# Macaron transformer block: MoE feed-forward, causal attention, MoE feed-forward

A Trainium2 kernel in raw Bass, and a series of changes to it. Each change is traced through the code, then its result is given.

The kernel runs a half-weighted mixture-of-experts feed-forward, causal multi-head attention with a normed residual, and a second half-weighted feed-forward, with one instruction stream per engine. In each `ffn` the PE fills `H_BANK` in `up`, the scalar engine applies GELU into `hid`, the PE fills `Y_BANK` in `down`, and the DVE adds the gated result into `acc`; the middle steps run in a `Fori` per engine. Attention is a software pipeline over heads, in which each `period` projects head c + 3, finds row maxima for head c + 2, exponentiates head c and applies values for head c − 1. The `w1`, `wq`, `wk` and `wv` weights and the activations they multiply are split into f16 high and low parts, and Pool copies `qs` into `qm` and masks the diagonal chunks of `probs`. Semaphores with running totals, computed in the loops by `cnt` or `pair_cnt` from the loop value and the step, order the work between engines.

## The inputs

The reference program's inputs, by name, type and shape:

~~~text
L0_attn_x: float32 [2, 1024, 128]
L0_attn_Wq: float32 [16, 128, 64]
L0_attn_Wk: float32 [16, 128, 64]
L0_attn_Wv: float32 [16, 128, 64]
L0_attn_Wo: float32 [1024, 128]
L0_attn_gamma: float32 [128]
L0_attn_beta: float32 [128]
L0_ffn_shared_w1: float32 [512, 128]
L0_ffn_shared_b1: float32 [512]
L0_ffn_shared_w2: float32 [128, 512]
L0_ffn_shared_b2: float32 [128]
L0_ffn_router_w: float32 [8, 128]
L0_ffn_router_b: float32 [8]
L0_ffn_spec_w1: float32 [8, 512, 128]
L0_ffn_spec_b1: float32 [8, 512]
L0_ffn_spec_w2: float32 [8, 128, 512]
L0_ffn_spec_b2: float32 [8, 128]
~~~

## The kernel

This version passes the check below.

~~~python
import concourse.bass as bass
from concourse import mybir
from contextlib import ExitStack
def macaron_block_kernel(nc, x, w1s, w1e, w2s, w2e, b1s, b1e, b2s, b2e, rw, rb, wq, wk, wv, wo, gamma, beta, out):
    f32, f16, bf16 = mybir.dt.float32, mybir.dt.float16, mybir.dt.bfloat16
    ALU, ACT, AX = mybir.AluOpType, mybir.ActivationFunctionType, mybir.AxisListType
    P = 128
    D = x.shape[2]
    NT = x.shape[1]
    S = 1024
    NB = NT * P // S
    QT = S // P
    E = wq.shape[2]
    NH = wq.shape[1]
    NEX = w1e.shape[1] + 1
    F = w1e.shape[2]
    FC = F // P
    TB = 4
    NBLK = NT // TB
    BLK = TB * P
    EPS, EPS_Y = 1e-5, 1e-3
    W1_UP = 64.0
    WA_UP = 16.0
    M_UP = 64.0
    NEG = -1e30
    SCALE = float(E) ** -0.5
    NHEADS = NB * NH
    VW = E + 1
    PAIRS = NH * E // P
    KCH = [(j, P * j, 512 - P * j) for j in range(4)] + [(j, 512, 512) for j in range(4)] + \
          [(j, P * j, S - P * j) for j in range(4, QT)]
    NCH = len(KCH)
    POFF = [sum(c[2] for c in KCH[:k]) for k in range(NCH)]
    PW = sum(c[2] for c in KCH)
    KIDX = {(j, 0 if q0 < 512 else 1): k for k, (j, q0, n) in enumerate(KCH)}
    DIAG = [k for k, (j, q0, n) in enumerate(KCH) if q0 == P * j]
    QCH = [(i, 0, P * (i + 1)) for i in range(4)] + \
          [c for i in range(4, QT) for c in ((i, 0, 512), (i, 512, P * (i + 1) - 512))]
    assert len(QCH) == NCH
    BLOCKS = [(i, j) for i in range(QT) for j in range(i + 1)]
    BPS = len(BLOCKS) // NCH
    PROJ_SLOTS = {3: 0, 5: 1, 7: 2, 9: 3}
    T_SLOTS = {1: 0, 3: 1}
    WO_SLOTS = {5: 0, 7: 1}
    V_SLOT = 10
    ctx = ExitStack()
    with ctx:
        def sb(name, shape, dt=f32):
            return ctx.enter_context(nc.sbuf_tensor(name, shape, dt))
        def sem(name):
            return ctx.enter_context(nc.semaphore(name))
        bank = [ctx.enter_context(nc.psum_tensor(f"bank{i}", [P, 512], f32)) for i in range(8)]
        res = sb("res", [P, NT, D])
        acc = sb("acc", [P, NT, D])
        xn = sb("xn", [P, NT, D])
        xh = sb("xh", [P, NT * P], f16)
        xl = sb("xl", [P, NT * P], f16)
        stats = sb("stats", [P, NT, 6])
        mv = sb("mv", [P, NT, 2])
        veps = sb("veps", [P, NT])
        sd = sb("sd", [P, NT])
        rstd = sb("rstd", [P, NT])
        w1h = sb("w1h", [P, NEX * F], f16)
        w1l = sb("w1l", [P, NEX * F], f16)
        w2 = sb("w2", [P, NEX, FC, D])
        b1 = sb("b1", [P, NEX * FC])
        b2 = sb("b2", [NEX, D])
        rw_sb = sb("rw_sb", [P, NEX - 1])
        rb_sb = sb("rb_sb", [P, NEX - 1])
        wqk_h = sb("wqk_h", [P, 2 * NH * 2 * E], f16)
        wqk_l = sb("wqk_l", [P, 2 * NH * 2 * E], f16)
        wqk_h5, wqk_l5 = (w[:, :].rearrange("p (i h r e) -> p i h r e", i=2, h=NH, r=2) for w in (wqk_h, wqk_l))
        wv_h = sb("wv_h", [P, NH * E], f16)
        wv_l = sb("wv_l", [P, NH * E], f16)
        wo_sb = sb("wo_sb", [P, PAIRS, D])
        gam = sb("gam", [P, D])
        bet = sb("bet", [P, D])
        identf = sb("identf", [P, P])
        identh = sb("identh", [P, P], f16)
        identb = sb("identb", [P, P], bf16)
        tri = sb("tri", [P, P], bf16)
        rev = sb("rev", [P, NEX - 1])
        lg = sb("lg", [P, NT, NEX - 1])
        lg2 = sb("lg2", [P, NT, NEX - 1])
        pr = sb("pr", [P, NT, NEX - 1])
        rk = sb("rk", [P, NT, NEX - 1])
        sel = [sb(f"sel{i}", [P, NT, NEX - 1]) for i in range(2)]
        top = [sb(f"top{i}", [P, NT]) for i in range(2)]
        first = sb("first", [P, NT])
        comb = sb("comb", [P, NT, NEX])
        probs = [sb(f"probs{i}", [P, PW]) for i in range(2)]
        qsks = sb("qsks", [P, 8 * S], f16)
        qs = [qsks[:, i * S:(i + 1) * S] for i in range(4)]
        ks = [qsks[:, (4 + i) * S:(5 + i) * S] for i in range(4)]
        qms = sb("qms", [E + 2, 4 * S], f16)
        qm = [qms[:, i * S:(i + 1) * S] for i in range(4)]
        km = [sb(f"km{i}", [E + 2, S], f16) for i in range(4)]
        vals = [sb(f"vals{i}", [P, QT, VW]) for i in range(4)]
        hpair = [sb(f"hpair{i}", [P, QT, 2 * E]) for i in range(NB)]
        hpT = [sb(f"hpT{i}", [P, BLK]) for i in range(2)]
        stage = probs[0][:, 0:NEX * F]
        xT = probs[1][:, 0:NT * P]
        hid = [qsks[:, :].bitcast(f32)[:, i * FC * BLK:(i + 1) * FC * BLK].rearrange("p (c n) -> p c n", c=FC)
               for i in range(2)]
        combT = qms[:, :].bitcast(f32)[0:NEX, :]
        mpart = sb("mpart", [P, QT, 2])
        negm = sb("negm", [P, QT])
        mhl = sb("mhl", [P, 2 * QT], f16)
        mrows = sb("mrows", [2 * QT, P], f16)
        rsum = sb("rsum", [P, 2, TB])
        S_BANK, A_BANK, O_BANK, J_BANK, V_BANK = bank[0:2], bank[2:4], bank[4:6], bank[6], bank[7]
        H_BANK, Y_BANK, R_BANK, T_BANK = bank[0:4], bank[4:6], bank[6], bank[6:8]
        x_in, rw_in, w1_in, w2_in, b_in, wa_in, wo_in = (sem(n) for n in
            ("x_in", "rw_in", "w1_in", "w2_in", "b_in", "wa_in", "wo_in"))
        w1s_in, out_done = sem("w1s_in"), sem("out_done")
        const_ready, whi_ready, wlo_ready = sem("const_ready"), sem("whi_ready"), sem("wlo_ready")
        zeroed = sem("zeroed")
        var_ready, sd_ready, xn_ready = sem("var_ready"), sem("sd_ready"), sem("xn_ready")
        xT_psum, xT_ready, xh_ready, xl_ready = sem("xT_psum"), sem("xT_ready"), sem("xh_ready"), sem("xl_ready")
        lg_psum, lgm_ready, pr_ready, comb_ready = sem("lg_psum"), sem("lgm_ready"), sem("pr_ready"), sem("comb_ready")
        h_psum, hid_ready, y_psum, acc_ready = sem("h_psum"), sem("hid_ready"), sem("y_psum"), sem("acc_ready")
        cT_psum, cT_ready, b2_psum, b2_added, res_ready = (sem(n) for n in
            ("cT_psum", "cT_ready", "b2_psum", "b2_added", "res_ready"))
        v_psum, v_ready = sem("v_psum"), sem("v_ready")
        proj_done, hi_ready, lo_ready, qm_ready = sem("proj_done"), sem("hi_ready"), sem("lo_ready"), sem("qm_ready")
        aux_done, max_done, mhl_ready, mT_psum, mrows_ready, mrow_in = (sem(n) for n in
            ("aux_done", "max_done", "mhl_ready", "mT_psum", "mrows_ready", "mrow_in"))
        main_done, exp_done, mask_done, pv_done, norm_done = (sem(n) for n in
            ("main_done", "exp_done", "mask_done", "pv_done", "norm_done"))
        hT_psum, hT_ready, wo_psum, y_ready = sem("hT_psum"), sem("hT_ready"), sem("wo_psum"), sem("y_ready")
        dve_step, pool_step = sem("dve_step"), sem("pool_step")
        def head_of(it, c):
            return it * 2 + c // 2 if it is not None else c // 2
        def cnt(per, it, c, plus=0):
            return per * c + plus if it is None else it * (4 * per) + (per * c + plus)
        def wait_count(eng, s, v):
            if not isinstance(v, int) or v > 0:
                eng.wait_ge(s, v)
        def pair_cnt(per, it, c, plus=0):
            done = 2 * (c // 4) + (c % 2)
            return per * done + plus if it is None else it * (2 * per) + (per * done + plus)
        def ends_pair(n, it, c):
            return live(n, it, c) and n % 4 >= 2
        def live(n, it, c):
            return it is not None or 0 <= n < NHEADS
        FIRST = 2
        LAST = FIRST + (NHEADS - 3 - FIRST) // 4 * 4 - 1
        def run_periods(eng, period):
            for t in range(-3, FIRST):
                period(None, t)
            with eng.Fori(0, (LAST + 1 - FIRST) // 4) as it:
                for c in range(FIRST, FIRST + 4):
                    period(it, c)
            for t in range(LAST + 1, NHEADS + 2):
                period(None, t)
        block = ctx.enter_context(nc.Block())
        @block.sync
        def _(sp):
            sp.dma_start(res[:, :, :], x).then_inc(x_in, 16)
            sp.dma_start(rw_sb[:, :], rw).then_inc(rw_in, 16)
            sp.dma_start(rb_sb[:, :], rb.partition_broadcast(P)).then_inc(rw_in, 16)
            sp.dma_start(stage[:, 0:F], w1s).then_inc(w1s_in, 16)
            sp.dma_start(stage[:, F:], w1e.rearrange("p e f -> p (e f)")).then_inc(w1_in, 16)
            sp.dma_start(b1[:, 0:FC], b1s).then_inc(b_in, 16)
            sp.dma_start(b1[:, FC:], b1e.rearrange("p e f -> p (e f)")).then_inc(b_in, 16)
            sp.dma_start(b2[0:1, :], b2s).then_inc(b_in, 16)
            sp.dma_start(b2[1:NEX, :], b2e).then_inc(b_in, 16)
            sp.dma_start(w2[:, 0], w2s).then_inc(w2_in, 16)
            sp.dma_start(w2[:, 1:], w2e).then_inc(w2_in, 16)
            sp.dma_start(gam[:, :], gamma.partition_broadcast(P)).then_inc(wo_in, 16)
            sp.dma_start(bet[:, :], beta.partition_broadcast(P)).then_inc(wo_in, 16)
            sp.dma_start(wo_sb[:, :, :], wo).then_inc(wo_in, 16)
            sp.wait_ge(whi_ready, NEX)
            sp.wait_ge(wlo_ready, NEX)
            for i, w in enumerate((wq, wk, wv)):
                sp.dma_start(stage[:, i * NH * E:(i + 1) * NH * E], w.rearrange("p h e -> p (h e)")).then_inc(wa_in, 16)
            def period(it, c):
                if live(c + 1, it, c):
                    sp.wait_ge(mrows_ready, cnt(1, it, c, 2))
                    sp.dma_start(qm[(c + 1) % 4][E:E + 2, :].rearrange("r (i q) -> r i q", i=QT),
                                 mrows[:, :]).then_inc(mrow_in, 16)
            run_periods(sp, period)
            for g in range(NBLK):
                sp.wait_ge(res_ready, 2 * NBLK + g + 1)
                sp.dma_start(out[:, TB * g:TB * (g + 1), :], res[:, TB * g:TB * (g + 1), :]).then_inc(out_done, 16)
            sp.wait_ge(out_done, 16 * NBLK)
        @block.gpsimd
        def _(pool):
            steps = [0]
            def link(ins):
                steps[0] += 1
                ins.then_inc(pool_step, 1)
                pool.wait_ge(pool_step, steps[0])
            for t in (identf, identh, identb):
                link(nc.gpsimd.memset(t[:, :], 0.0))
                link(nc.gpsimd.affine_select(out=t[:, :], in_=t[:, :], compare_op=ALU.not_equal, fill=1.0, base=0,
                                             pattern=[[-1, P]], channel_multiplier=1))
            link(nc.gpsimd.memset(tri[:, :], 0.0))
            link(nc.gpsimd.affine_select(out=tri[:, :], in_=tri[:, :], compare_op=ALU.is_ge, fill=NEG, base=0,
                                         pattern=[[-1, P]], channel_multiplier=1))
            for e in range(NEX - 1):
                link(nc.gpsimd.memset(rev[:, e:e + 1], float(NEX - 1 - e)))
            for i in range(4):
                link(nc.gpsimd.memset(km[i][E:E + 2, :], M_UP))
            nc.gpsimd.memset(mpart[:, :, :], -3e38)
            nc.gpsimd.memset(comb[:, :, 0:1], 1.0)
            for i in range(4):
                nc.gpsimd.memset(vals[i][:, :, E:VW], 1.0)
            nc.gpsimd.memset(acc[:, :, :], 0.0).then_inc(const_ready, 1)
            def period(it, c):
                for k in DIAG:
                    if k == 8 and live(c + 3, it, c):
                        pool.wait_ge(hi_ready, cnt(4, it, c, 14))
                        if live(c, it, c):
                            pool.wait_ge(mask_done, cnt(8, it, c, 4))
                        wait_count(pool, main_done, cnt(NCH, it, c, 0))
                        pool.nop(nofuse=True)
                        nc.gpsimd.tensor_copy(qm[(c + 3) % 4][0:E, :], qs[(c + 3) % 4][0:E, :]).then_inc(qm_ready, 1)
                    if live(c, it, c):
                        if k in (0, 8):
                            v = cnt(1, it, c, 3 if k == 0 else 4)
                            pool.wait_ge(qm_ready, min(v, NHEADS) if it is None else v)
                        pool.wait_ge(exp_done, cnt(NCH, it, c, k + 1))
                        pool.nop(nofuse=True)
                        d = probs[c % 2][:, POFF[k]:POFF[k] + P]
                        nc.gpsimd.affine_select(out=d, in_=d, compare_op=ALU.is_ge, fill=0.0, base=0,
                                                pattern=[[1, P]], channel_multiplier=-1).then_inc(mask_done, 1)
            run_periods(pool, period)
            pool.wait_ge(xn_ready, 3 * NT)
            nc.gpsimd.memset(acc[:, :, :], 0.0).then_inc(zeroed, 1)
        @block.scalar
        def _(act):
            def root(u):
                act.wait_ge(var_ready, u + 1)
                nc.scalar.activation(sd[:, :], veps[:, :], ACT.Sqrt).then_inc(sd_ready, 1)
            def evacuate_transposes(v):
                for g in range(NBLK):
                    act.wait_ge(xT_psum, v * NBLK + g + 1)
                    nc.scalar.copy(xT[:, g * BLK:(g + 1) * BLK], T_BANK[g % 2][:, :]).then_inc(xT_ready, 1)
                    nc.scalar.copy(xh[:, g * BLK:(g + 1) * BLK], T_BANK[g % 2][:, :]).then_inc(xh_ready, 1)
            def ffn(f):
                act.wait_ge(lgm_ready, f + 1)
                nc.scalar.activation(pr[:, :, :], pr[:, :, :], ACT.Exp).then_inc(pr_ready, 1)
                def gelu_step(it, c):
                    e = c // NBLK if it is None else it + c // NBLK
                    for j in range(FC):
                        act.wait_ge(h_psum, cnt(FC, it, c, f * NEX * NBLK * FC + j + 1))
                        wait_count(act, y_psum, cnt(TB, it, c, TB * (f * NEX * NBLK - 1)))
                        act.nop(nofuse=True)
                        nc.scalar.activation(hid[c % 2][:, j, :], H_BANK[j][:, :], ACT.Gelu_apprx_tanh,
                                             bias=b1[:, bass.ds(e * FC + j, 1)],
                                             scale=1.0 / W1_UP).then_inc(hid_ready, 1)
                if f == 0:
                    act.wait_ge(b_in, 64)
                for s in range(2):
                    gelu_step(None, s)
                with act.Fori(0, NEX - 1) as it:
                    for c in range(2, 2 + NBLK):
                        gelu_step(it, c)
                for s in range(NBLK * (NEX - 1) + 2, NBLK * NEX):
                    gelu_step(None, s)
                for g in range(NBLK):
                    act.wait_ge(cT_psum, f * NBLK + g + 1)
                    nc.scalar.copy(combT[:, g * BLK:(g + 1) * BLK], T_BANK[g % 2][0:NEX, :]).then_inc(cT_ready, 1)
            for e in range(NEX):
                act.wait_ge(w1s_in if e == 0 else w1_in, 16)
                nc.scalar.mul(w1h[:, e * F:(e + 1) * F], stage[:, e * F:(e + 1) * F], W1_UP).then_inc(whi_ready, 1)
                if e == 0:
                    root(0)
                    evacuate_transposes(0)
            act.wait_ge(wa_in, 48)
            for i in range(2):
                for r in range(2):
                    src = stage[:, i * NH * E:(i + 1) * NH * E].rearrange("p (h e) -> p h e", e=E)
                    nc.scalar.mul(wqk_h5[:, i, :, r, :], src, WA_UP).then_inc(whi_ready, 1)
            nc.scalar.mul(wv_h[:, :], stage[:, 2 * NH * E:3 * NH * E], WA_UP).then_inc(whi_ready, 1)
            ffn(0)
            root(1)
            evacuate_transposes(1)
            def period(it, c):
                for k in range(NCH):
                    if live(c, it, c):
                        j, q0, n = KCH[k]
                        act.wait_ge(main_done, cnt(NCH, it, c, k + 1))
                        if k == 0:
                            wait_count(act, pv_done, cnt(2, it, c, -2))
                            wait_count(act, mask_done, cnt(8, it, c, -8))
                        nc.scalar.activation(probs[c % 2][:, POFF[k]:POFF[k] + n], S_BANK[k % 2][:, 0:n], ACT.Exp,
                                             scale=SCALE).then_inc(exp_done, 1)
                    if k == 2 and live(c + 1, it, c):
                        act.wait_ge(mT_psum, cnt(1, it, c, 2))
                        wait_count(act, mrow_in, cnt(16, it, c, 16))
                        nc.scalar.copy(mrows[:, :], J_BANK[:, :].bitcast(f16)[0:2 * QT, 0:P]).then_inc(mrows_ready, 1)
                    if k - 1 in PROJ_SLOTS and live(c + 3, it, c):
                        g = PROJ_SLOTS[k - 1]
                        act.wait_ge(proj_done, cnt(4, it, c, 12 + g + 1))
                        dst = (qs if g < 2 else ks)[(c + 3) % 4]
                        nc.scalar.mul(dst[:, 512 * (g % 2):512 * (g % 2) + 512], J_BANK[:, :],
                                      1.0 / WA_UP).then_inc(hi_ready, 1)
                    if k in T_SLOTS and ends_pair(c - 2, it, c):
                        q = T_SLOTS[k]
                        act.wait_ge(hT_psum, pair_cnt(2, it, c - 2, q + 1))
                        wait_count(act, wo_psum, pair_cnt(2, it, c - 2, 0))
                        nc.scalar.copy(hpT[q][:, :], V_BANK[:, :]).then_inc(hT_ready, 1)
                    if k == V_SLOT and live(c + 1, it, c):
                        act.wait_ge(v_psum, cnt(1, it, c, 2))
                        nc.scalar.mul(vals[(c + 1) % 4][:, :, 0:E], V_BANK[:, :].rearrange("p (t e) -> p t e", e=E),
                                      1.0 / WA_UP).then_inc(v_ready, 1)
            run_periods(act, period)
            root(2)
            root(3)
            evacuate_transposes(2)
            ffn(1)
        @block.vector
        def _(dve):
            steps = [0]
            def link(ins):
                steps[0] += 1
                ins.then_inc(dve_step, 1)
                dve.wait_ge(dve_step, steps[0])
            def norm(u, src, eps):
                for t in range(NT):
                    last = nc.vector.bn_stats(stats[:, t, :], src[:, t, :])
                link(last)
                for t in range(NT):
                    last = nc.vector.bn_aggr(mv[:, t, :], stats[:, t, :])
                link(last)
                nc.vector.tensor_scalar(veps[:, :], mv[:, :, 1], eps, None, ALU.add).then_inc(var_ready, 1)
                dve.wait_ge(sd_ready, u + 1)
                link(nc.vector.reciprocal(rstd[:, :], sd[:, :]))
                for t in range(NT):
                    nc.vector.tensor_scalar(xn[:, t, :], src[:, t, :], mv[:, t, 0:1], rstd[:, t:t + 1],
                                            ALU.subtract, ALU.mult).then_inc(xn_ready, 1)
            def low_parts(v):
                for g in range(NBLK):
                    dve.wait_ge(xh_ready, v * NBLK + g + 1)
                    cols = slice(g * BLK, (g + 1) * BLK)
                    nc.vector.tensor_tensor(xl[:, cols], xT[:, cols], xh[:, cols], ALU.subtract).then_inc(xl_ready, 1)
            def over(t):
                return t[:, :].unsqueeze(2).to_broadcast([P, NT, NEX - 1])
            def pick(i, src):
                link(nc.vector.tensor_reduce(top[i][:, :], src, AX.X, ALU.max))
                link(nc.vector.tensor_tensor(rk[:, :, :], src, over(top[i]), ALU.is_equal))
                rv = rev[:, :].unsqueeze(1).to_broadcast([P, NT, NEX - 1])
                link(nc.vector.tensor_tensor(rk[:, :, :], rk[:, :, :], rv, ALU.mult))
                link(nc.vector.tensor_reduce(first[:, :], rk[:, :, :], AX.X, ALU.max))
                link(nc.vector.tensor_tensor(sel[i][:, :, :], rk[:, :, :], over(first), ALU.is_equal))
            def router(f):
                dve.wait_ge(lg_psum, f + 1)
                rbv = rb_sb[:, :].unsqueeze(1).to_broadcast([P, NT, NEX - 1])
                link(nc.vector.tensor_tensor(lg[:, :, :], R_BANK[:, 0:NT * (NEX - 1)].rearrange("p (t e) -> p t e", t=NT),
                                             rbv, ALU.add))
                pick(0, lg[:, :, :])
                nc.vector.tensor_tensor(pr[:, :, :], lg[:, :, :], over(top[0]), ALU.subtract).then_inc(lgm_ready, 1)
                link(nc.vector.scalar_tensor_tensor(lg2[:, :, :].rearrange("p t e -> p (t e)"),
                                                    sel[0][:, :, :].rearrange("p t e -> p (t e)"), NEG,
                                                    lg[:, :, :].rearrange("p t e -> p (t e)"), ALU.mult, ALU.add))
                pick(1, lg2[:, :, :])
                link(nc.vector.tensor_tensor(sel[0][:, :, :], sel[0][:, :, :], sel[1][:, :, :], ALU.add))
                dve.wait_ge(pr_ready, f + 1)
                link(nc.vector.tensor_tensor(lg2[:, :, :], pr[:, :, :], sel[0][:, :, :], ALU.mult))
                link(nc.vector.tensor_reduce(first[:, :], lg2[:, :, :], AX.X, ALU.add))
                link(nc.vector.reciprocal(top[1][:, :], first[:, :]))
                nc.vector.tensor_tensor(comb[:, :, 1:NEX], lg2[:, :, :], over(top[1]), ALU.mult).then_inc(comb_ready, 1)
            def ffn(f):
                router(f)
                dve.wait_ge(comb_ready, f + 1)
                base = f * NEX * NBLK
                def combine_step(it, c):
                    e = c // NBLK if it is None else it + c // NBLK
                    for j in range(TB):
                        t = TB * (c % NBLK) + j
                        if j == 0:
                            dve.wait_ge(y_psum, cnt(TB, it, c, TB * (base + 1)))
                        if c >= NBLK:
                            dve.wait_ge(acc_ready, cnt(TB, it, c, TB * base + j + 1 - TB * NBLK))
                        nc.vector.scalar_tensor_tensor(acc[:, t, :], Y_BANK[c % 2][:, j * P:(j + 1) * P],
                                                       comb[:, t, bass.ds(e, 1)], acc[:, t, :],
                                                       ALU.mult, ALU.add).then_inc(acc_ready, 1)
                if f == 1:
                    dve.wait_ge(zeroed, 1)
                for s in range(NBLK):
                    combine_step(None, s)
                with dve.Fori(0, NEX - 1) as it:
                    for c in range(NBLK, 2 * NBLK):
                        combine_step(it, c)
                dve.wait_ge(acc_ready, TB * (base + NEX * NBLK))
                for g in range(NBLK):
                    dve.wait_ge(b2_psum, f * NBLK + g + 1)
                    av = acc[:, TB * g:TB * (g + 1), :].rearrange("p t d -> p (t d)")
                    rv = res[:, TB * g:TB * (g + 1), :].rearrange("p t d -> p (t d)")
                    ins = nc.vector.tensor_tensor(av, H_BANK[g][:, :], av, ALU.add)
                    ins.then_inc(b2_added, 1)
                    dve.wait_ge(b2_added, f * NBLK + g + 1)
                    ins = nc.vector.scalar_tensor_tensor(rv, av, 0.5, rv, ALU.mult, ALU.add)
                    ins.then_inc(res_ready, 1)
                dve.wait_ge(res_ready, (2 * f + 1) * NBLK)
            dve.wait_ge(const_ready, 1)
            dve.wait_ge(x_in, 16)
            norm(0, res, EPS)
            def split_w1(e):
                dve.wait_ge(whi_ready, e + 1)
                cols = slice(e * F, (e + 1) * F)
                nc.vector.scalar_tensor_tensor(w1l[:, cols], stage[:, cols], W1_UP, w1h[:, cols],
                                               ALU.mult, ALU.subtract).then_inc(wlo_ready, 1)
            split_w1(0)
            low_parts(0)
            dve.wait_ge(rw_in, 32)
            for e in range(1, NEX):
                split_w1(e)
            for i in range(2):
                for r in range(2):
                    dve.wait_ge(whi_ready, NEX + 2 * i + r + 1)
                    src = stage[:, i * NH * E:(i + 1) * NH * E].rearrange("p (h e) -> p h e", e=E)
                    nc.vector.scalar_tensor_tensor(wqk_l5[:, i, :, r, :], src, WA_UP, wqk_h5[:, i, :, r, :],
                                                   ALU.mult, ALU.subtract).then_inc(wlo_ready, 1)
            dve.wait_ge(whi_ready, NEX + 5)
            nc.vector.scalar_tensor_tensor(wv_l[:, :], stage[:, 2 * NH * E:3 * NH * E], WA_UP, wv_h[:, :],
                                           ALU.mult, ALU.subtract).then_inc(wlo_ready, 1)
            ffn(0)
            norm(1, res, EPS)
            low_parts(1)
            dve.wait_ge(xn_ready, 2 * NT)
            link(nc.vector.tensor_copy(acc[:, :, :], xn[:, :, :]))
            def period(it, c):
                for k in range(NCH):
                    if live(c + 2, it, c):
                        i, k0, n = QCH[k]
                        dve.wait_ge(aux_done, cnt(NCH, it, c, 2 * NCH + k + 1))
                        if k == 0:
                            wait_count(dve, mhl_ready, cnt(3, it, c, 4))
                        nc.vector.tensor_reduce(mpart[:, i, k0 // 512:k0 // 512 + 1], A_BANK[k % 2][:, 0:n], AX.X,
                                                ALU.max).then_inc(max_done, 1)
                    if k - 1 in PROJ_SLOTS and live(c + 3, it, c):
                        g = PROJ_SLOTS[k - 1]
                        b = (c + 3) % 4
                        cols = slice(512 * (g % 2), 512 * (g % 2) + 512)
                        dve.wait_ge(hi_ready, cnt(4, it, c, 12 + g + 1))
                        if g < 2:
                            nc.vector.scalar_tensor_tensor(qs[b][E:P, cols], J_BANK[E:P, :], 1.0 / WA_UP, qs[b][E:P, cols],
                                                           ALU.mult, ALU.subtract).then_inc(lo_ready, 1)
                        else:
                            nc.vector.scalar_tensor_tensor(km[b][0:E, cols], J_BANK[0:E, :], 1.0 / WA_UP, ks[b][0:E, cols],
                                                           ALU.mult, ALU.subtract).then_inc(lo_ready, 1)
                    if k in (4, 11) and live(c - 1, it, c):
                        q = k // 11
                        dve.wait_ge(pv_done, cnt(2, it, c, -2 + q + 1))
                        o = O_BANK[q][:, 0:TB * VW].rearrange("p (i e) -> p i e", e=VW)
                        nc.vector.reciprocal(rsum[:, q, :], o[:, :, E]).then_inc(norm_done, 1)
                        dve.wait_ge(norm_done, cnt(4, it, c, -4 + 2 * q + 1))
                        half = slice(E * ((c - 1) // 2 % 2), E * ((c - 1) // 2 % 2) + E)
                        nc.vector.tensor_tensor(hpair[(c - 1) % 2][:, TB * q:TB * (q + 1), half], o[:, :, 0:E],
                                                rsum[:, q, :].unsqueeze(2).to_broadcast([P, TB, E]),
                                                ALU.mult).then_inc(norm_done, 1)
                    if k in WO_SLOTS and ends_pair(c - 2, it, c):
                        q = WO_SLOTS[k]
                        dve.wait_ge(wo_psum, pair_cnt(2, it, c - 2, q + 1))
                        wait_count(dve, y_ready, pair_cnt(2, it, c - 2, q))
                        t0 = QT * (c % 2) + TB * q
                        yv = acc[:, t0:t0 + TB, :].rearrange("p t d -> p (t d)")
                        nc.vector.tensor_tensor(yv, V_BANK[:, :], yv, ALU.add).then_inc(y_ready, 1)
                if live(c + 2, it, c):
                    dve.wait_ge(max_done, cnt(NCH, it, c, 3 * NCH))
                    wait_count(dve, mT_psum, cnt(1, it, c, 2))
                    nc.vector.tensor_reduce(negm[:, :], mpart[:, :, :], AX.X, ALU.max, negate=True).then_inc(mhl_ready, 1)
                    dve.wait_ge(mhl_ready, cnt(3, it, c, 7))
                    nc.vector.tensor_scalar(mhl[:, 0:QT], negm[:, :], 1.0 / M_UP, None, ALU.mult).then_inc(mhl_ready, 1)
                    dve.wait_ge(mhl_ready, cnt(3, it, c, 8))
                    nc.vector.scalar_tensor_tensor(mhl[:, QT:2 * QT], negm[:, :], 1.0 / M_UP, mhl[:, 0:QT],
                                                   ALU.mult, ALU.subtract).then_inc(mhl_ready, 1)
            run_periods(dve, period)
            dve.wait_ge(y_ready, 2 * NHEADS // 2)
            norm(2, acc, EPS_Y)
            dve.wait_ge(xn_ready, 3 * NT)
            dve.wait_ge(wo_in, 48)
            for t in range(NT):
                last = nc.vector.tensor_tensor(xn[:, t, :], xn[:, t, :], gam[:, :], ALU.mult)
            link(last)
            for t in range(NT):
                last = nc.vector.tensor_tensor(xn[:, t, :], xn[:, t, :], bet[:, :], ALU.add)
            link(last)
            for t in range(NT):
                last = nc.vector.tensor_tensor(res[:, t, :], res[:, t, :], xn[:, t, :], ALU.add)
                if t % TB == TB - 1:
                    last.then_inc(res_ready, 1)
            dve.wait_ge(res_ready, 2 * NBLK)
            norm(3, res, EPS)
            low_parts(2)
            ffn(1)
        @block.tensor
        def _(pe):
            def transposes(v, u):
                for g in range(NBLK):
                    if g >= 2:
                        pe.wait_ge(xh_ready, v * NBLK + g - 1)
                    for j in range(TB):
                        t = TB * g + j
                        pe.wait_ge(xn_ready, u * NT + t + 1)
                        last = nc.tensor.transpose(T_BANK[g % 2][:, j * P:(j + 1) * P], xn[:, t, :], identf[:, :])
                    last.then_inc(xT_psum, 1)
            def ffn(f, v):
                base = f * NEX * NBLK
                pe.wait_ge(xT_ready, (v + 1) * NBLK)
                pe.wait_ge(xh_ready, (v + 1) * NBLK)
                for t in range(NT):
                    last = nc.tensor.matmul(R_BANK[:, t * (NEX - 1):(t + 1) * (NEX - 1)], xT[:, t * P:(t + 1) * P],
                                            rw_sb[:, :], start=True, stop=True)
                last.then_inc(lg_psum, 1)
                def up(it, c, j):
                    e = c // NBLK if it is None else it + c // NBLK
                    wait_count(pe, hid_ready, cnt(FC, it, c, FC * (base - 1) + j + 1))
                    tok = slice((c % NBLK) * BLK, (c % NBLK + 1) * BLK)
                    wcol = bass.ds(e * F + j * P, P)
                    nc.tensor.matmul(H_BANK[j][:, :], w1h[:, wcol], xh[:, tok], start=True, stop=False)
                    nc.tensor.matmul(H_BANK[j][:, :], w1h[:, wcol], xl[:, tok], start=False, stop=False)
                    nc.tensor.matmul(H_BANK[j][:, :], w1l[:, wcol], xh[:, tok], start=False,
                                     stop=True).then_inc(h_psum, 1)
                def down(it, c, j):
                    e = c // NBLK if it is None else it + c // NBLK
                    if j == 0:
                        wait_count(pe, acc_ready, cnt(TB, it, c, TB * (base - 1)))
                        pe.wait_ge(hid_ready, cnt(FC, it, c, FC * (base + 1)))
                    for k in range(FC):
                        last = nc.tensor.matmul(Y_BANK[c % 2][:, j * P:(j + 1) * P], hid[c % 2][:, k, j * P:(j + 1) * P],
                                                w2[:, bass.ds(e, 1), k, :], start=(k == 0), stop=(k == FC - 1))
                    last.then_inc(y_psum, 1)
                pe.wait_ge(xl_ready, (v + 1) * NBLK)
                if f == 0:
                    pe.wait_ge(wlo_ready, NEX)
                    pe.wait_ge(w2_in, 32)
                for j in range(FC):
                    up(None, 0, j)
                for j in range(FC):
                    up(None, 1, j)
                    down(None, 0, j)
                with pe.Fori(0, NEX - 1) as it:
                    for c in range(2, 2 + NBLK):
                        for j in range(FC):
                            up(it, c, j)
                            down(it, c - 1, j)
                for s in range(NBLK * (NEX - 1) + 2, NBLK * NEX):
                    for j in range(FC):
                        up(None, s, j)
                        down(None, s - 1, j)
                for j in range(TB):
                    down(None, NBLK * NEX - 1, j)
                pe.wait_ge(comb_ready, f + 1)
                if f == 0:
                    pe.wait_ge(b_in, 64)
                for g in range(NBLK):
                    if g >= 2:
                        pe.wait_ge(cT_ready, f * NBLK + g - 1)
                    for j in range(TB):
                        last = nc.tensor.transpose(T_BANK[g % 2][0:NEX, j * P:(j + 1) * P], comb[:, TB * g + j, :], identf[:, :])
                    last.then_inc(cT_psum, 1)
                pe.wait_ge(hid_ready, FC * (base + NEX * NBLK))
                for g in range(NBLK):
                    pe.wait_ge(cT_ready, f * NBLK + g + 1)
                    for j in range(TB):
                        t = TB * g + j
                        last = nc.tensor.matmul(H_BANK[g][:, j * P:(j + 1) * P], combT[:, t * P:(t + 1) * P], b2[:, :],
                                                start=True, stop=True)
                    last.then_inc(b2_psum, 1)
            pe.wait_ge(const_ready, 1)
            pe.wait_ge(rw_in, 32)
            transposes(0, 0)
            ffn(0, 0)
            transposes(1, 1)
            pe.wait_ge(xl_ready, 2 * NBLK)
            pe.wait_ge(wlo_ready, NEX + 5)
            pe.wait_ge(b2_added, NBLK)
            pe.wait_ge(wo_in, 48)
            def period(it, c):
                m = c - 1
                waited = set()
                for k in range(NCH):
                    if live(c, it, c):
                        j, q0, n = KCH[k]
                        b = c % 4
                        if k == 0:
                            pe.wait_ge(lo_ready, cnt(4, it, c, 4))
                            pe.wait_ge(qm_ready, cnt(1, it, c, 1))
                            pe.wait_ge(mrow_in, cnt(16, it, c, 16))
                        wait_count(pe, exp_done, cnt(NCH, it, c, k - 1))
                        dst, keys = S_BANK[k % 2][:, 0:n], slice(j * P, (j + 1) * P)
                        nc.tensor.matmul(dst, ks[b][:, keys], qs[b][:, q0:q0 + n], start=True, stop=False)
                        nc.tensor.matmul(dst, km[b][:, keys], qm[b][:, q0:q0 + n], start=False,
                                         stop=True).then_inc(main_done, 1)
                    if live(c + 2, it, c):
                        i, k0, n = QCH[k]
                        b = (c + 2) % 4
                        if k == 0:
                            pe.wait_ge(lo_ready, cnt(4, it, c, 12))
                        wait_count(pe, max_done, cnt(NCH, it, c, 2 * NCH + k - 1))
                        diag = k0 + n == P * (i + 1)
                        last = nc.tensor.matmul(A_BANK[k % 2][:, 0:n], qs[b][:, i * P:(i + 1) * P], ks[b][:, k0:k0 + n],
                                                start=True, stop=not diag)
                        if diag:
                            last = nc.tensor.matmul(A_BANK[k % 2][:, n - P:n], identb[:, :], tri[:, :],
                                                    start=False, stop=True)
                        last.then_inc(aux_done, 1)
                    if k == 1 and live(c + 1, it, c):
                        v = cnt(4, it, c, 12)
                        pe.wait_ge(lo_ready, min(v, 4 * NHEADS) if it is None else v)
                        pe.wait_ge(mhl_ready, cnt(3, it, c, 6))
                        nc.tensor.transpose(J_BANK[:, :].bitcast(f16)[0:2 * QT, 0:P], mhl[:, :],
                                            identh[:, :]).then_inc(mT_psum, 1)
                    if k in PROJ_SLOTS and live(c + 3, it, c):
                        g = PROJ_SLOTS[k]
                        wait_count(pe, lo_ready, cnt(4, it, c, 12 + g))
                        if g == 0:
                            wait_count(pe, mrows_ready, cnt(1, it, c, 2))
                        wcol = bass.ds(head_of(it, c + 3) * P + (g // 2) * NH * P, P)
                        t0 = ((c + 3) % 2) * S + 512 * (g % 2)
                        nc.tensor.matmul(J_BANK[:, :], wqk_h[:, wcol], xh[:, t0:t0 + 512], start=True, stop=False)
                        nc.tensor.matmul(J_BANK[:, :], wqk_h[:, wcol], xl[:, t0:t0 + 512], start=False, stop=False)
                        nc.tensor.matmul(J_BANK[:, :], wqk_l[:, wcol], xh[:, t0:t0 + 512], start=False,
                                         stop=True).then_inc(proj_done, 1)
                    if k in T_SLOTS and ends_pair(c - 2, it, c):
                        q = T_SLOTS[k]
                        if q == 0:
                            pe.wait_ge(norm_done, cnt(4, it, c, -4))
                            v = cnt(1, it, c, 1)
                            pe.wait_ge(v_ready, min(v, NHEADS) if it is None else v)
                        else:
                            pe.wait_ge(hT_ready, pair_cnt(2, it, c - 2, 1))
                        for j in range(TB):
                            last = nc.tensor.transpose(V_BANK[:, j * P:(j + 1) * P], hpair[c % 2][:, TB * q + j, :],
                                                       identf[:, :])
                        last.then_inc(hT_psum, 1)
                    if k in WO_SLOTS and ends_pair(c - 2, it, c):
                        q = WO_SLOTS[k]
                        pe.wait_ge(hT_ready, pair_cnt(2, it, c - 2, 2))
                        if q == 1:
                            pe.wait_ge(y_ready, pair_cnt(2, it, c - 2, 1))
                        pair = (c - 2) // 4 if it is None else it + (c - 2) // 4
                        for j in range(TB):
                            last = nc.tensor.matmul(V_BANK[:, j * P:(j + 1) * P], hpT[q][:, j * P:(j + 1) * P],
                                                    wo_sb[:, bass.ds(pair, 1), :], start=True, stop=True)
                        last.then_inc(wo_psum, 1)
                    if k == V_SLOT and live(c + 1, it, c):
                        if ends_pair(c - 2, it, c):
                            pe.wait_ge(y_ready, pair_cnt(2, it, c - 2, 2))
                        wait_count(pe, v_ready, cnt(1, it, c, 1))
                        wv = bass.ds(head_of(it, c + 1) * E, E)
                        for j in range(QT):
                            tok = slice(((c + 1) % 2) * S + j * P, ((c + 1) % 2) * S + (j + 1) * P)
                            dst = V_BANK[:, j * E:(j + 1) * E]
                            nc.tensor.matmul(dst, xh[:, tok], wv_h[:, wv], start=True, stop=False)
                            nc.tensor.matmul(dst, xh[:, tok], wv_l[:, wv], start=False, stop=False)
                            last = nc.tensor.matmul(dst, xl[:, tok], wv_h[:, wv], start=False, stop=True)
                        last.then_inc(v_psum, 1)
                    if live(m, it, c):
                        for i, j in BLOCKS[BPS * k:BPS * (k + 1)]:
                            q = i // TB
                            if (i, j) == (0, 0):
                                pe.wait_ge(v_ready, cnt(1, it, c, 0))
                            if j == 0 and i % TB == 0:
                                wait_count(pe, norm_done, cnt(4, it, c, -8 + 2 * q + 2))
                            ch = KIDX[(j, q)]
                            if i == j:
                                pe.wait_ge(mask_done, cnt(8, it, c, -8 + i + 1))
                            elif ch not in waited:
                                pe.wait_ge(exp_done, cnt(NCH, it, c, -NCH + ch + 1))
                            waited.add(ch)
                            p0 = POFF[ch] + i * P - KCH[ch][1]
                            last = nc.tensor.matmul(O_BANK[q][:, (i % TB) * VW:(i % TB + 1) * VW],
                                                    probs[m % 2][:, p0:p0 + P],
                                                    vals[m % 4][:, j, :],
                                                    start=(j == 0), stop=(j == i))
                            if i == j and i % TB == TB - 1:
                                last.then_inc(pv_done, 1)
            run_periods(pe, period)
            transposes(2, 3)
            ffn(1, 2)
def kernel(L0_attn_x, L0_attn_Wq, L0_attn_Wk, L0_attn_Wv, L0_attn_Wo, L0_attn_gamma, L0_attn_beta,
           L0_ffn_shared_w1, L0_ffn_shared_b1, L0_ffn_shared_w2, L0_ffn_shared_b2, L0_ffn_router_w, L0_ffn_router_b,
           L0_ffn_spec_w1, L0_ffn_spec_b1, L0_ffn_spec_w2, L0_ffn_spec_b2):
    import numpy as np
    import concourse.bacc as bacc
    from concourse.bass_utils import run_bass_kernel_spmd
    P = 128
    B, S, D = L0_attn_x.shape
    NEX, F, _ = L0_ffn_spec_w1.shape
    NT, FC = B * S // P, F // P
    laid = {
        "x": L0_attn_x.reshape(NT, P, D).transpose(1, 0, 2),
        "w1s": L0_ffn_shared_w1.T,
        "w1e": L0_ffn_spec_w1.transpose(2, 0, 1),
        "w2s": L0_ffn_shared_w2.T.reshape(FC, P, D).transpose(1, 0, 2),
        "w2e": L0_ffn_spec_w2.transpose(2, 0, 1).reshape(FC, P, NEX, D).transpose(1, 2, 0, 3),
        "b1s": L0_ffn_shared_b1.reshape(FC, P).T,
        "b1e": L0_ffn_spec_b1.reshape(NEX, FC, P).transpose(2, 0, 1),
        "b2s": L0_ffn_shared_b2.reshape(1, D),
        "b2e": L0_ffn_spec_b2,
        "rw": L0_ffn_router_w.T,
        "rb": L0_ffn_router_b,
        "wq": L0_attn_Wq.transpose(1, 0, 2),
        "wk": L0_attn_Wk.transpose(1, 0, 2),
        "wv": L0_attn_Wv.transpose(1, 0, 2),
        "wo": L0_attn_Wo.reshape(-1, P, D).transpose(1, 0, 2),
        "gamma": L0_attn_gamma,
        "beta": L0_attn_beta,
    }
    nc = bacc.Bacc("TRN2", target_bir_lowering=False, num_devices=1)
    arrays = {n: np.ascontiguousarray(a) for n, a in laid.items()}
    args = [nc.dram_tensor(n, a.shape, mybir.dt.from_np(a.dtype), kind="ExternalInput").ap() for n, a in arrays.items()]
    out = nc.dram_tensor("out", (P, NT, D), mybir.dt.float32, kind="ExternalOutput").ap()
    macaron_block_kernel(nc, *args, out)
    r = run_bass_kernel_spmd(nc, [arrays], core_ids=[0])
    y = r.results[0]["out"]
    return y.transpose(1, 0, 2).reshape(B, S, D)
~~~

## The check

Each version is built for the chip and then run in the instruction-level simulator with its race detector on. The run must end, and the outputs must be finite and agree with the reference within bounds. A version can fail by a data race (a PSUM bank conflict among them), a semaphore race, a deadlock, NaN or inf, wrong values, a read of memory that it has not written, or a refusal by the build. The simulator fills memory that was never written with NaN and refuses most reads of bytes that still belong to an earlier tile.

## Change 1, to the kernel above

~~~diff
--- before.py
+++ after.py
@@ -370,8 +370,7 @@
                     e = c // NBLK if it is None else it + c // NBLK
                     for j in range(TB):
                         t = TB * (c % NBLK) + j
-                        if j == 0:
-                            dve.wait_ge(y_psum, cnt(TB, it, c, TB * (base + 1)))
+                        dve.wait_ge(y_psum, cnt(TB, it, c, TB * base + j + 1))
                         if c >= NBLK:
                             dve.wait_ge(acc_ready, cnt(TB, it, c, TB * base + j + 1 - TB * NBLK))
                         nc.vector.scalar_tensor_tensor(acc[:, t, :], Y_BANK[c % 2][:, j * P:(j + 1) * P],
~~~

The DVE `combine_step` now waits on `y_psum` before every slice `j`, for a count of `cnt(TB, it, c, TB * base + j + 1)`, instead of once per step for all `TB` slices. Two things are to be checked: whether the DVE read of a `Y_BANK[c % 2]` slice never overlaps a PE write to that bank, and whether each `y_psum` count is reached only after `down` has finished that slice.

`Y_BANK` is `bank[4:6]`, and one bank is `[P, 512]` in f32, so the four slices of a step share one 2 KiB bank on all 128 partitions. In `down` the PE ends each slice with `last.then_inc(y_psum, 1)`. Its only wait for the DVE, on `acc_ready`, stands under `if j == 0`, so slices 1 to 3 follow with nothing holding them back from the DVE.

Take step 0 with `base` 0. The DVE's wait for slice 0 asks for 1, which `down(None, 0, 0)` supplies. The DVE may then read columns 0 to 127 of `bank[4]` while the PE goes on to `down(None, 0, 1)` and `down(None, 0, 2)`, writing columns 128 to 383 of the same bank. The `up` calls between wait on `hid_ready`, a scalar-engine count. The Trainium skill's PSUM page forbids two engines on one bank and quadrant at once, whatever the bytes.

Each count itself is right: slice j of step c is increment 4(`base` + c) + j + 1. It proves the slice finished, not the bank free, so the read races the PE's writes.

Verdict: it fails with a data race.

Result: the version failed with a data race.

~~~text
PsumBankConflict: PSUM bank conflict (core 0): DVE READ(bank4) and the earlier PE WRITE(bank4) both use PSUM bank 4, partitions 0-31, and nothing orders them: the earlier instruction is PE instruction #64 and engine DVE is only synchronized with PE instructions through #51. Two engines may not access one 2048-byte PSUM bank within the same 32-partition quadrant at the same time, reads included and whether or not their bytes overlap (here partitions 0-127 on PE and 0-127 on DVE): the bank is one single-ported RAM per partition and the hardware does not arbitrate. On trn2 the NEFF runs to completion and NRT reports TRAINIUM_NC_ERROR_TYPE_PSUM_COLLISION (NRT_EXEC_COMPLETED_WITH_ERR, code 1004), a colliding read can return corrupted data and a colliding Activation or DVE write is mostly dropped; measured for every pairing of a PE write, an Activation read or write and a DVE read or write in one block, clean across quadrants and across banks. Order the two with a semaphore wait, or put them on different banks. (neuron-cc's scheduler fences such pairs, in a pass concourse does not run; Tile serializes the accesses to each PSUM bank.)
[cut]
~~~

## Change 2, to the kernel above

~~~diff
--- before.py
+++ after.py
@@ -112,7 +112,7 @@
         H_BANK, Y_BANK, R_BANK, T_BANK = bank[0:4], bank[4:6], bank[6], bank[6:8]
         x_in, rw_in, w1_in, w2_in, b_in, wa_in, wo_in = (sem(n) for n in
             ("x_in", "rw_in", "w1_in", "w2_in", "b_in", "wa_in", "wo_in"))
-        w1s_in, out_done = sem("w1s_in"), sem("out_done")
+        out_done = sem("out_done")
         const_ready, whi_ready, wlo_ready = sem("const_ready"), sem("whi_ready"), sem("wlo_ready")
         zeroed = sem("zeroed")
         var_ready, sd_ready, xn_ready = sem("var_ready"), sem("sd_ready"), sem("xn_ready")
@@ -159,7 +159,7 @@
             sp.dma_start(res[:, :, :], x).then_inc(x_in, 16)
             sp.dma_start(rw_sb[:, :], rw).then_inc(rw_in, 16)
             sp.dma_start(rb_sb[:, :], rb.partition_broadcast(P)).then_inc(rw_in, 16)
-            sp.dma_start(stage[:, 0:F], w1s).then_inc(w1s_in, 16)
+            sp.dma_start(stage[:, 0:F], w1s).then_inc(w1_in, 16)
             sp.dma_start(stage[:, F:], w1e.rearrange("p e f -> p (e f)")).then_inc(w1_in, 16)
             sp.dma_start(b1[:, 0:FC], b1s).then_inc(b_in, 16)
             sp.dma_start(b1[:, FC:], b1e.rearrange("p e f -> p (e f)")).then_inc(b_in, 16)
@@ -263,7 +263,7 @@
                     act.wait_ge(cT_psum, f * NBLK + g + 1)
                     nc.scalar.copy(combT[:, g * BLK:(g + 1) * BLK], T_BANK[g % 2][0:NEX, :]).then_inc(cT_ready, 1)
             for e in range(NEX):
-                act.wait_ge(w1s_in if e == 0 else w1_in, 16)
+                act.wait_ge(w1_in, 16 if e == 0 else 32)
                 nc.scalar.mul(w1h[:, e * F:(e + 1) * F], stage[:, e * F:(e + 1) * F], W1_UP).then_inc(whi_ready, 1)
                 if e == 0:
                     root(0)
~~~

The change drops `w1s_in`, lets both loads into `stage` increment `w1_in`, and has the scalar engine wait for 16 before expert 0 and 32 before the others. Two things are to be checked: whether `w1_in` at 16 means that all of `stage[:, 0:F]` has landed, and whether `split_w1`, waiting only on `whi_ready`, reads `stage` after its data has landed.

The sync engine issues the load into `stage[:, 0:F]` and then the load into `stage[:, F:]` with no wait between, and both carry `.then_inc(w1_in, 16)`. Each spans 128 partitions, so each runs on 16 DMA engines, and every engine adds 1 when its own share has landed.

The Trainium skill's DMA page says that two transfers in flight on one semaphore can fill each other's count. Eight engines that have finished both loads make 16 while the other eight have not finished the first. `act.wait_ge(w1_in, 16 if e == 0 else 32)` at `e == 0` then passes on increments of either load, and `nc.scalar.mul` reads parts of `stage[:, 0:F]` that have not landed.

`split_w1(e)` reads `stage` behind `whi_ready` e + 1, which the scalar `mul` of that expert supplies. For `e` from 1 on, that `mul` follows 32, the full total of both loads, so its data is there. For expert 0 the DVE inherits the ambiguous wait. The fault is met first at the scalar engine's wait: a semaphore race.

Verdict: it fails with a semaphore race.

Result: the version failed with a semaphore race.

~~~text
SemaphoreRace: Activation (I-655) waits for semaphore $102 w1_in >= 16, which can be met by SP (I-55) (incremented it to 16) and also by SP (I-56) (incremented it to 32): on hardware the wait may pass after either.
~~~

## Change 3, to the kernel above

~~~diff
--- before.py
+++ after.py
@@ -246,7 +246,6 @@
                     for j in range(FC):
                         act.wait_ge(h_psum, cnt(FC, it, c, f * NEX * NBLK * FC + j + 1))
                         wait_count(act, y_psum, cnt(TB, it, c, TB * (f * NEX * NBLK - 1)))
-                        act.nop(nofuse=True)
                         nc.scalar.activation(hid[c % 2][:, j, :], H_BANK[j][:, :], ACT.Gelu_apprx_tanh,
                                              bias=b1[:, bass.ds(e * FC + j, 1)],
                                              scale=1.0 / W1_UP).then_inc(hid_ready, 1)
~~~

The change removes the `nop(nofuse=True)` that stood between the two waits and the activation in `gelu_step`. Two things are to be checked: whether `hid[c % 2][:, j, :]` is written only after the `y_psum` wait has passed, and whether the activation inside the `Fori` can be built with its register-valued waits on `h_psum` and `y_psum` beside the `bass.ds` offset of `b1`.

`hid[c % 2][:, j, :]` at step s was last read by `down` of step s − 2, where each of the `TB` = 4 slices ends with `last.then_inc(y_psum, 1)`. The wait asks for 4(s − 1) beyond the 4·`f * NEX * NBLK` of earlier work, exactly the total after that `down`. For steps 0 and 1 of the first `ffn` the value is −4 or 0, `wait_count` emits nothing, and no earlier step has read that `hid[c % 2]`. The removed `nop` wrote nothing and incremented nothing. The wait still precedes the activation in the scalar engine's stream, so the write stays behind it.

Inside `act.Fori` both counts and the offset `bass.ds(e * FC + j, 1)` depend on `it`. In the same kernel `combine_step` places the loop-valued waits on `y_psum` and `acc_ready` directly before an instruction that takes `comb[:, t, bass.ds(e, 1)]`. On the scalar engine, the `Exp` at `k == 0` stands directly behind `main_done`, `pv_done` and `mask_done`. Loop-valued waits and a loop-valued offset thus build without a separator.

Verdict: it passes the check.

Result: the version passed the check.
